# A change to a kernel

A Trainium2 kernel in raw Bass. Each change is traced through the code before it is run; then its result is given, and at the end why.

## The inputs

From the reference program:

~~~python
kernel_name = 'mk_flamingo_gated_d2_seqx_r8_c1a875'
~~~

The reference program's inputs, by name, type and shape:

~~~text
x: float32 [32, 128, 128]
ctx_1024: float32 [32, 128, 128]
g_xattn: float32 [2]
g_ffn: float32 [2]
L0_xattn_Wq: float32 [128, 128]
L0_xattn_bq: float32 [128]
L0_xattn_Wk: float32 [128, 128]
L0_xattn_bk: float32 [128]
L0_xattn_Wv: float32 [128, 128]
L0_xattn_bv: float32 [128]
L0_xattn_Wo: float32 [128, 128]
L0_xattn_bo: float32 [128]
L0_ffn_Wqkv: float32 [6, 128, 3072]
L0_ffn_q_scale: float32 [6, 64]
L0_ffn_k_scale: float32 [6, 64]
L0_ffn_Wo: float32 [6, 1024, 128]
L0_ffn_ln_g: float32 [6, 128]
L0_ffn_ln_b: float32 [6, 128]
L0_ffn_W1: float32 [6, 128, 682]
L0_ffn_b1: float32 [6, 682]
L0_ffn_W2: float32 [6, 341, 128]
L0_ffn_b2: float32 [6, 128]
L1_xattn_Wq: float32 [128, 128]
L1_xattn_bq: float32 [128]
L1_xattn_Wk: float32 [128, 128]
L1_xattn_bk: float32 [128]
L1_xattn_Wv: float32 [128, 128]
L1_xattn_bv: float32 [128]
L1_xattn_Wo: float32 [128, 128]
L1_xattn_bo: float32 [128]
L1_ffn_weight_q: int8 [128, 128]
L1_ffn_weight_scale: float32 [128]
L1_ffn_bias: float32 [128]
~~~

## The kernel

This version passes the check below. Parts that the changes do not touch are left out, as marked.

~~~python
from contextlib import ExitStack
import numpy as np
import concourse.bass as bass
from concourse import mybir
F32 = mybir.dt.float32
BF16 = mybir.dt.bfloat16
I32 = mybir.dt.int32
I8 = mybir.dt.int8
ALU = mybir.AluOpType
ACT = mybir.ActivationFunctionType
X = mybir.AxisListType.X
XY = mybir.AxisListType.XY
P = 128
NB, S, D = 32, 128, 128
GB = 4
GT = GB * S
NG = NB // GB
# ... lines 18 to 21 left out
DEPTH, HD, WIN = 6, 64, 32
HALF = HD // 2
INNER = H * HD
IT = INNER // P
# ... lines 26 to 28 left out
BANKS = 8
BANK = 512
# ... lines 31 to 35 left out
ROUND = 1.5 * 2.0 ** 23
# ... lines 37 to 39 left out
AMAX_EPS = 1e-6
QK_SCALE = 8.0
NEAR = 2 * WIN
# ... lines 43 to 53 left out
def each(n):
    def of(stage):
        def run(u, *more):
            if 0 <= u < n:
                stage(u, *more)
        return run
    return of
def closing(stage):
    def run(u, *more):
        if u % GB == GB - 1:
            stage(u // GB, *more)
    return run
def second(stage):
    def run(u, *more):
        if u % 2 == 1:
            stage(u // 2, *more)
    return run
def opening(stage):
    def run(u, *more):
        if u % GB == 0:
            stage(u // GB, *more)
# ... lines 75 to 80 left out
        self.free = [()] * n
# ... lines 82 to 84 left out
        self.free[i] = taken
def build(nc, dram):
    stack = ExitStack()
    with stack:
        def sb(name, shape, dt=F32, where=stack):
            return where.enter_context(nc.sbuf_tensor(name, shape, dt))
        def sem(name):
            return stack.enter_context(nc.semaphore(name))
        psum = stack.enter_context(nc.psum_tensor("psum", [P, BANKS, BANK], F32))
        pairs = [psum[:, 2 * i:2 * i + 2, :].rearrange("p a n -> p (a n)") for i in range(BANKS // 2)]
        xres = sb("xres", [P, NB, S])
        y = sb("y", [P, NB, S])
        consts = sb("consts", [P, CONSTS])
        ident = consts[:, 0:P]
# ... lines 99 to 111 left out
        def group(t, g):
            return t[:, g * GB:(g + 1) * GB, :].rearrange("p b s -> p (b s)")
# ... lines 114 to 127 left out
        w_scale, f_bias = sb("f_w_scale", [P, D]), sb("f_bias", [P, D])
        w_qkv = sb("w_qkv", [P, NB * S])
        w_o = sb("w_o", [P, IT, D])
# ... lines 131 to 189 left out
            def bank(stage, n):
                return psum[:, bank_of[stage, n], :]
# ... lines 192 to 264 left out
                def mix(b):
                    banks.fill(pe, bank_of["mix", b], (mix_copied, b + 1))
                    pe.wait_ge(vpadded, b + 1)
                    for j in range(4):
                        for c in range(4):
                            mm = pe.matmul(bank("mix", b)[32 * c:32 * c + 32, 0:S], vpad[b % 3][:, P * j + 32 * c:P * j + 32 * c + 32],
                                           expo[b % 2][:, 4 * c + j, :], start=j == 0, stop=j == 3, tile_position=(0, 32 * c))
                    mm.then_inc(mixed, 1)
                @each(NB)
                @opening
                def project_out(g):
                    banks.fill(pe, bank_of["out", g], (gated, g + 1))
                    pe.wait_ge(mix_copied, GB * g + GB)
                    pe.matmul(bank("out", g), w_o[:, :], mixedT[g % 2][:, :], start=True, stop=True).then_inc(out_made, 1)
# ... lines 279 to 359 left out
                def gate_out(g):
                    act.wait_ge(out_made, g + 1)
                    if g >= 2:
                        act.wait_ge(added, g - 1)
                    act.activation(update[g % 2][:, :], bank("out", g), ACT.Identity, bias=gated_b_o[:, :],
                                   scale=gates[:, 0:1]).then_inc(gated, 1)
# ... lines 366 to 420 left out
                def row_maxima(b, half):
                    dve.wait_ge(scored[half], b + 1)
                    if b >= 2:
                        dve.wait_ge(exped[0], b - 1)
                    dve.tensor_reduce(negmax[b % 2][:, 8 * half:8 * half + 8], pairs[2 + half].rearrange("p (h n) -> p h n", h=8),
                                      axis=X, op=ALU.max, negate=True).then_inc(maxed[half], 1)
# ... lines 427 to 440 left out
                def invert(b):
                    dve.wait_ge(exped[0], b + 1)
                    dve.wait_ge(summed, b + 1)
                    dve.reciprocal(total[b % 2][:, :], total[b % 2][:, :]).then_inc(inverted, 1)
# ... lines 445 to 484 left out
                def add_out(g):
                    pool.wait_ge(gated, g + 1)
                    pool.tensor_tensor(group(xres, g), group(xres, g), update[g % 2][:, :], ALU.add).then_inc(added, 1)
# ... lines 488 to 514 left out
        x0_sp, x0_pe, x0_act, x0_dve, x0_pool, queries_made, all_scored, all_mixed, weighed, normed = first_attention()
        local_banks = Banks(BANKS // 2)
        def local_layers(phase):
# ... lines 518 to 561 left out
            mixed, mix_copied, out_made, y_mid = sem("mixed"), sem("mix_copied"), sem("out_made"), sem("y_mid")
            mlp_xs_ready, mean_made, centred_made, mlp_squared = (
                sem("mlp_xs_ready"), sem("mean_made"), sem("centred_made"), sem("mlp_squared"))
            variance_made, spread_logged, rooted, scaled, xn_ready = (
# ... lines 566 to 572 left out
            pair_of, turn = {}, 0
# ... lines 574 to 678 left out
            def pe(pe, onward):
                banks = local_banks
# ... lines 681 to 698 left out
                def transpose_qk(u, part):
# ... lines 700 to 702 left out
                    for t in range(IT):
                        tr = pe.transpose(pairs[i][:, t * S:(t + 1) * S],
# ... lines 705 to 707 left out
                def scores(u):
# ... lines 709 to 712 left out
                    for t in range(IT):
                        for window in range(S // WIN):
                            these = slice(window * WIN, (window + 1) * WIN)
                            near = slice(max(window - 1, 0) * WIN, max(window + 1, 2) * WIN)
                            for j in range(2):
                                rows = slice(HD * j, HD * j + HD)
                                at = j * BANK + t * NEAR
# ... lines 720 to 725 left out
                def mix(u):
# ... lines 727 to 731 left out
                    for t in range(IT // 2):
                        for windows, source in ((slice(0, 2), 0), (slice(2, 3), 1), (slice(3, 4), 2)):
                            for c in range(2):
                                for half in range(2):
                                    rows, cols = slice(HD * half, HD * half + HD), slice(HD * c, HD * c + HD)
# ... lines 737 to 744 left out
                                    at = half * BANK + t * S
# ... lines 746 to 751 left out
                def project_out(n):
                    i, tokens = pair_of["out", n], slice(n % 2 * GT // 2, (n % 2 + 1) * GT // 2)
                    banks.fill(pe, i, (y_mid, n + 1))
                    pe.wait_ge(mix_copied, 2 * n + 2)
                    if n % (2 * NG) == 0:
                        pe.wait_ge(wo_loaded, WO * (n // (2 * NG) + 1))
                    for t in range(IT):
                        mm = pe.matmul(pairs[i][:, 0:GT // 2], w_o[:, t, :], outT[:, t, tokens], start=t == 0, stop=t == IT - 1)
                    mm.then_inc(out_made, 1)
# ... lines 761 to 863 left out
            def act(act, onward):
# ... lines 865 to 973 left out
                def mlp_gelu(g, t):
# ... lines 975 to 979 left out
                    act.activation(gelu[0:n, t, :], pair(f"up{t}", g)[0:n, BANK:BANK + GT], ACT.Gelu,
                                   bias=b_1[0:n, 3 + t:4 + t]).then_inc(gelu_made, 1)
# ... lines 982 to 1058 left out
            def dve(dve, onward):
# ... lines 1060 to 1103 left out
                def row_maxima(u):
                    dve.wait_ge(masked, u + 1)
                    if u >= 2:
                        dve.wait_ge(lowered, u - 1)
                    dve.tensor_reduce(negmax[u % 2][:, :], probs[u % 3][:, :, :], axis=X, op=ALU.max, negate=True).then_inc(maxed, 1)
# ... lines 1109 to 1125 left out
                def add_out(n):
                    g, half = n // 2, slice((n % (2 * NG)) * 2, (n % (2 * NG)) * 2 + 2)
                    y2 = y[:, half, :].rearrange("p b s -> p (b s)")
                    dve.wait_ge(out_made, n + 1)
                    if g >= NG:
                        dve.wait_ge(y_ready, g - NG + 1)
                    dve.wait_ge(xs_ready, g + 1)
                    dve.tensor_tensor(y2, y2, pair("out", n)[:, 0:GT // 2], ALU.add).then_inc(y_mid, 1)
# ... lines 1134 to 1221 left out
            def pool(pool, onward):
# ... lines 1223 to 1240 left out
                def rotate(u, part):
# ... lines 1242 to 1244 left out
                    pool.tensor_tensor(rotated[u % 2][:, part].rearrange("p h (s d) -> p s h d", s=2),
                                       halves(times_cos[part][:, :]), halves(times_sin[part][:, :]), ALU.add).then_inc(rotations[part], 1)
                @each(UNITS)
                def normalise(u, part):
# ... lines 1249 to 1251 left out
                    pool.tensor_tensor(rt, rt, rnorm[u % 2][:, part * H:(part + 1) * H].unsqueeze(2).broadcast_to([P, H, HD]),
                                       ALU.mult).then_inc(normalised[part], 1)
                @each(UNITS)
                @closing
                def mlp_scale(g):
                    pool.wait_ge(rooted, g + 1)
                    pool.tensor_tensor(centred[:, :], centred[:, :], spread[:, :], ALU.mult).then_inc(scaled, 1)
# ... lines 1259 to 1295 left out
            def y_final(engine, g):
                engine.wait_ge(y_ready, NG * (DEPTH - 1) + g + 1)
            return load_first, sp, pe, act, dve, pool, queries_done, y_final
        f0_load, f0_sp, f0_pe, f0_act, f0_dve, f0_pool, queries_done, y_final = local_layers(1)
        def second_attention(phase):
            with ExitStack() as here:
# ... lines 1302 to 1304 left out
                gated_b_o = tile("gated_bo", [P, 1])
                ctx = w_qkv[:, :].rearrange("p (g n) -> p g n", g=NG)
                centred = [tile(f"centred{i}", [P, GT]) for i in range(2)]
                spread = [tile(f"spread{i}", [P, GT]) for i in range(2)]
                queries = [tile(f"queries{i}", [P, GT]) for i in range(2)]
                keys = [tile(f"keys{i}", [P, 4, GT]) for i in range(2)]
                vpad = [tile(f"vpad{i}", [P, 4 * GSTEP]) for i in range(2)]
                ones = tile("ones", [P, 4 * (XPAD + XD)])
                wq = tile("f_wq", [P, D], BF16)
# ... lines 1314 to 1318 left out
                mixedT = [tile(f"mixedT{i}", [P, GT]) for i in range(2)]
                update = [tile(f"update{i}", [P, GT]) for i in range(2)]
                xt = [tile(f"f_xt{i}", [P, GB, D]) for i in range(2)]
                xt_biased = [tile(f"f_xt_biased{i}", [P, GB, D]) for i in range(2)]
                cen = [tile(f"f_cen{i}", [P, GB, D]) for i in range(2)]
                stats = [tile(f"f_stats{i}", [P, GB, 6]) for i in range(2)]
                meanvar = [tile(f"f_meanvar{i}", [P, GB, 2]) for i in range(2)]
                rstd, amax, inv = ([tile(f"f_{n}{i}", [P, GB]) for i in range(2)] for n in ("rstd", "amax", "inv"))
                steps = [tile(f"f_steps{i}", [P, GB, D], BF16) for i in range(2)]
                stepsT = [tile(f"f_stepsT{i}", [P, GT], BF16) for i in range(2)]
                scales = [tile(f"f_scales{i}", [P, GB, D]) for i in range(2)]
                result = [tile(f"f_result{i}", [P, GB, D]) for i in range(2)]
            w_q, w_k, w_v, w_o = x1_w
# ... lines 1332 to 1343 left out
            mixed, den_logged, den_inverted, mix_made = (
                sem("x1_mixed"), sem("x1_den_logged"), sem("x1_den_inverted"), sem("x1_mix_made"))
            out_made, gated, added = sem("x1_out_made"), sem("x1_gated"), sem("x1_added")
            weights_made = sem("f1_weights_made")
            WQ, SCALE, BIAS = 1, 2, 3
            x_turned, x_copied, stat_made, stat_joined = (
                sem("f1_x_turned"), sem("f1_x_copied"), sem("f1_stat_made"), sem("f1_stat_joined"))
            logged, rooted, normed, amax_made, row_scales = (
                sem("f1_logged"), sem("f1_rooted"), sem("f1_normed"), sem("f1_amax_made"), sem("f1_row_scales"))
            AMAX, INV = 1, 2
            quantised = sem("f1_quantised")
            SCALED, ROUNDED, STEPPED = 1, 2, 3
            steps_turned, steps_copied, multiplied = sem("f1_steps_turned"), sem("f1_steps_copied"), sem("f1_multiplied")
            scales_made, x_biased, rescaled, finished = (
# ... lines 1358 to 1374 stand in the diff
                for dst, src in ((w_q[:, :], "x1_wqT"), (w_k[:, :], "x1_wkT"), (w_v[:, :], "x1_wvT"), (w_o[:, :], "x1_woT"),
                                 (b_q, "x1_bq"), (b_k, "x1_bk"), (b_v, "x1_bv"), (b_o, "x1_bo"), (wq8[:, :], "f1_wT")):
                    sp.dma_start(dst, dram[src]).then_inc(loaded, 16)
                sp.dma_start(w_scale[:, :], dram["f1_scale"].partition_broadcast(P)).then_inc(loaded, 16)
                sp.dma_start(f_bias[:, :], dram["f1_bias"].partition_broadcast(P)).then_inc(loaded, 16)
# ... lines 1380 to 1391 stand in the diff
                    banks.free[i] = local_banks.free[i // 2]
                pe.wait_ge(loaded, LOADED)
                banks.fill(pe, 3, (biases_made, 3))
                pe.matmul(psum[:, 3, 0:1], w_o[:, :], b_v, start=True, stop=True).then_inc(out_bias_made, 1)
                @each(NB)
                @opening
                def mean(g):
                    banks.fill(pe, bank_of["mean", g], (ln_centred_made, before + g + 1))
                    pe.wait_ge(residual_added, g + 1)
                    pe.matmul(bank("mean", g), mean_mat[:, :], group(xres, g), start=True, stop=True).then_inc(ln_mean_made, 1)
                @each(NB)
                @opening
                def variance(g):
                    banks.fill(pe, bank_of["variance", g], (ln_logged, before + g + 1))
                    pe.wait_ge(ln_squared, before + g + 1)
                    pe.matmul(bank("variance", g), mean_mat[:, :], spread[g % 2][:, :], start=True, stop=True).then_inc(ln_variance_made, 1)
                @each(NB)
                @opening
                def project_k(g):
                    banks.fill(pe, bank_of["k", g], (biased_dve, DVE_BIASES * g + 2), (biased_act, ACT_BIASES * g + 2))
                    if g == 0:
                        pe.wait_ge(ctx_here, 16)
                    pe.matmul(bank("k", g), w_k[:, :], ctx[:, g, :], start=True, stop=True).then_inc(k_projected, 1)
                @each(NB)
                @opening
                def project_v(g):
                    banks.fill(pe, bank_of["v", g], (v_placed, g + 1))
                    for i in range(GB):
                        mm = pe.matmul(bank("v", g)[:, i * D:(i + 1) * D], ctx[:, g, i * S:(i + 1) * S], w_v[:, :], start=True, stop=True)
# ... lines 1421 to 1423 left out
                def project_q(g):
                    banks.fill(pe, bank_of["q", g], (biased_act, ACT_BIASES * g + 3))
                    pe.wait_ge(ln_scaled, before + g + 1)
                    pe.matmul(bank("q", g), w_q[:, :], group(y, g), start=True, stop=True).then_inc(q_projected, 1)
                @each(NB)
                def scores(b, half):
                    g, cols = b // GB, slice((b % GB) * S, (b % GB + 1) * S)
                    banks.fill(pe, 4 + 2 * half, (exped[half], b + 1))
# ... lines 1432 to 1434 left out
                    for j in range(2):
                        rows = slice(32 * (2 * half + j), 32 * (2 * half + j) + 32)
                        mm = pe.matmul(psum[:, 4 + 2 * half + j, :].rearrange("p (r n) -> p r n", r=4), queries[g % 2][rows, cols],
                                       keys[g % 2][rows, :, cols], start=True, stop=True, tile_position=(rows.start, 0))
                    mm.then_inc(scored[half], 1)
                @each(NB)
                def transpose_weights(b, t):
                    i = bank_of[f"t{t}", b]
                    banks.fill(pe, i, (clipped, TURNS * b + t + 1))
                    pe.wait_ge(normalised[t // 2], b + 1)
                    for r in range(4):
                        tr = pe.transpose(psum[:, i, r * S:(r + 1) * S], expo[b % 2][:, 4 * t + r, :], ident)
                    tr.then_inc(turned, 1)
                @each(NB)
                def mix(b):
                    i, v, at = bank_of["mix", b], vpad[b // GB % 2], (b % GB) * P
                    banks.fill(pe, i, (mix_made, b + 1))
                    pe.wait_ge(clipped, TURNS * (b + 1))
                    pe.wait_ge(v_placed, b // GB + 1)
                    if b == 0:
                        pe.wait_ge(pad_ready, PADS)
                    for j in range(4):
                        for c in range(4):
                            pe.matmul(psum[32 * c:32 * c + 32, i, 0:S], v[:, GT * j + at + 32 * c:GT * j + at + 32 * c + 32],
                                      probsT[b % 2][:, 4 * c + j, :], start=j == 0, stop=j == 3, tile_position=(0, 32 * c))
                    for j in range(4):
                        for c in range(4):
# ... lines 1462 to 1498 stand in the diff
                yield
                variance(0)
                yield
                mean(GB)
                yield
                project_k(0)
                project_v(0)
                yield
                project_q(0)
# ... lines 1508 to 1530 stand in the diff
                def square(g):
                    act.wait_ge(ln_centred_made, before + g + 1)
                    if g >= 2:
                        act.wait_ge(ln_scaled, before + g - 1)
                    act.activation(spread[g % 2][:, :], centred[g % 2][:, :], ACT.Square).then_inc(ln_squared, 1)
                @each(NB)
                @opening
                def root(g):
                    act.wait_ge(ln_variance_made, before + g + 1)
                    act.activation(spread[g % 2][:, :], bank("variance", g), ACT.Ln, bias=eps[:, 0:1]).then_inc(ln_logged, 1)
                    act.wait_ge(ln_logged, before + g + 1)
                    act.activation(spread[g % 2][:, :], spread[g % 2][:, :], ACT.Exp, scale=-0.5).then_inc(ln_rooted, 1)
                @each(NB)
                @opening
                def bias_k(g, j):
# ... lines 1546 to 1549 left out
                    act.activation(keys[g % 2][:, j, :], bank("k", g), ACT.Identity, bias=b_k_part[:, j:j + 1],
                                   scale=head_parts[:, j:j + 1]).then_inc(biased_act, 1)
                @each(NB)
                @opening
                def bias_q(g):
# ... lines 1555 to 1557 left out
                    act.activation(queries[g % 2][:, :], bank("q", g), ACT.Identity, bias=b_q, scale=inv_root).then_inc(biased_act, 1)
                @each(NB)
                @opening
                def place_v(g):
# ... lines 1562 to 1566 left out
                    places = vpad[g % 2][:, :].rearrange("p (j n) -> p j n", j=4)[:, :, 0:GT].rearrange("p j (m r) -> p j m r", r=XPAD)
                    act.copy(places[:, :, :, 0:XD], bank("v", g).rearrange("p (m j d) -> p j m d", j=4, d=XD)).then_inc(v_placed, 1)
                @each(NB)
                def exponentials(b, half):
# ... lines 1571 to 1573 left out
                    for h in range(8 * half, 8 * half + 8):
                        e = act.activation(expo[b % 2][:, h, :], psum[:, 4 + h // 4, (h % 4) * S:(h % 4 + 1) * S], ACT.Exp,
                                           bias=negmax[b % 2][:, h:h + 1], accum_out=total[b % 2][:, h:h + 1])
                    e.then_inc(exped[half], 1)
                @each(NB)
                def invert_sums(b):
                    act.wait_ge(mixed, b + 1)
                    if b >= 2:
                        act.wait_ge(mix_made, b - 1)
# ... lines 1583 to 1621 stand in the diff
                square(GB)
                yield
                root(0)
                yield
# ... lines 1626 to 1628 left out
                bias_k(0, 3)
                yield
                place_v(0)
                bias_q(0)
# ... lines 1633 to 1652 stand in the diff
                @opening
                def residual(g):
                    y_final(dve, g)
                    dve.scalar_tensor_tensor(group(xres, g), group(y, g), gates[:, 2:3], group(xres, g), ALU.mult,
                                             ALU.add).then_inc(residual_added, 1)
                residual(0)
                dve.wait_ge(loaded, LOADED)
                dve.tensor_scalar(b_q, b_q, inv_root, None, ALU.mult).then_inc(biases_made, 1)
                dve.tensor_scalar(b_k_part[:, :], head_parts, b_k, None, ALU.mult).then_inc(biases_made, 1)
                dve.tensor_copy(wq[:, :], wq8[:, :].bitcast(I8)).then_inc(weights_made, 1)
                dve.tensor_scalar(w_scale[:, :], w_scale[:, :], gates[:, 3:4], None, ALU.mult).then_inc(weights_made, 1)
                dve.tensor_scalar(f_bias[:, :], f_bias[:, :], gates[:, 3:4], None, ALU.mult).then_inc(weights_made, 1)
# ... lines 1665 to 1667 left out
                dve.tensor_tensor(gated_b_o[:, :], psum[:, 3, 0:1], b_o, ALU.add).then_inc(biases_made, 1)
                dve.wait_ge(biases_made, 3)
                dve.tensor_tensor(gated_b_o[:, :], gated_b_o[:, :], gates[:, 1:2], ALU.mult).then_inc(biases_made, 1)
# ... lines 1671 to 1673 left out
                def centre(g):
# ... lines 1675 to 1677 left out
                    dve.tensor_tensor(centred[g % 2][:, :], group(xres, g), bank("mean", g), ALU.subtract).then_inc(ln_centred_made, 1)
                @each(NB)
                @opening
                def bias_k(g, j):
# ... lines 1682 to 1684 left out
                    dve.tensor_scalar(keys[g % 2][:, j, :], bank("k", g), head_parts[:, j:j + 1], b_k_part[:, j:j + 1],
                                      ALU.mult, ALU.add).then_inc(biased_dve, 1)
                @each(NB)
                def row_maxima(b, half):
                    dve.wait_ge(scored[half], b + 1)
                    if b >= 2:
                        dve.wait_ge(exped[half], b - 1)
                    dve.tensor_reduce(negmax[b % 2][:, 8 * half:8 * half + 8], pairs[2 + half].rearrange("p (h n) -> p h n", h=8),
                                      axis=X, op=ALU.max, negate=True).then_inc(maxed[half], 1)
                @each(NB)
                def invert(b, half):
                    t8 = total[b % 2][:, 8 * half:8 * half + 8]
                    dve.wait_ge(exped[half], b + 1)
                    dve.reciprocal(t8, t8).then_inc(inverted, 1)
                @each(NB)
                def clip_weights(b, t):
                    dve.wait_ge(turned, TURNS * b + t + 1)
                    if b >= 2:
                        dve.wait_ge(mixed, b - 1)
                    dve.tensor_scalar(probsT[b % 2][:, 4 * t:4 * t + 4, :].rearrange("p h n -> p (h n)"), bank(f"t{t}", b), CLIP_EPS, None,
                                      ALU.max).then_inc(clipped, 1)
                @each(NB)
                def divide_mix(b):
                    g = b // GB
                    dve.wait_ge(den_inverted, b + 1)
                    if g >= 2:
# ... lines 1711 to 1767 stand in the diff
                yield
                bias_k(0, 0)
                bias_k(0, 1)
                residual(2 * GB)
                yield
                residual(3 * GB)
# ... lines 1774 to 1798 stand in the diff
                    pool.memset(t[:, :], 0.0).then_inc(pad_ready, 1)
                pool.wait_ge(pad_ready, PADS - 1)
                pool.memset(ones[:, :].rearrange("p (j n) -> p j n", j=4)[:, :, 0:XD], 1.0).then_inc(pad_ready, 1)
                @each(NB)
                @opening
                def scale(g):
                    pool.wait_ge(ln_rooted, before + g + 1)
                    pool.tensor_tensor(group(y, g), centred[g % 2][:, :], spread[g % 2][:, :], ALU.mult).then_inc(ln_scaled, 1)
                @each(NB)
                def normalise(b, half):
                    heads = slice(8 * half, 8 * half + 8)
# ... lines 1810 to 1868 stand in the diff
        @block.sync
        def _(sp):
            sp.dma_start(xres[:, 0:GB * REST, :].rearrange("p b s -> p (b s)"), dram["xT"][:, 0:REST * GT]).then_inc(x_loaded, 16)
            sp.dma_start(consts[:, :], dram["consts"]).then_inc(consts_loaded, 16)
            sp.dma_start(gates[:, 0:2], dram["g_xattn"].partition_broadcast(P)).then_inc(gates_loaded, 16)
            sp.dma_start(gates[:, 2:4], dram["g_ffn"].partition_broadcast(P)).then_inc(gates_loaded, 16)
# ... lines 1875 to 1897 left out
        def _(dve):
            dve.wait_ge(consts_loaded, 16)
            dve.tensor_copy(ident_bf[:, :], ident).then_inc(masks_ready, 1)
# ... lines 1901 to 1908 left out
        def _(pool):
            pool.memset(mean_mat[:, :], 1.0 / D).then_inc(mean_ready, 1)
# ... lines 1911 to 1916 left out
def shape_constants():
# ... lines 1918 to 1929 left out
    scale = base[None, :] ** power[:, None]
    cos, sin = np.cos(freqs), np.sin(freqs)
    both = []
    for s, e in ((scale, QK_SCALE), (1.0 / scale, 1.0)):
        both += [cos * s * e, cos * s * e, -sin * s * e, sin * s * e]
    parts = (np.arange(P)[:, None] % XPAD // XD == np.arange(4)[None, :])
    return np.concatenate([np.eye(P), band, past] + both + [parts], axis=1).astype(np.float32)
# ... lines 1937 to 1947 left out
def mixed_rows(w):
    heads = [mixed_head(t // (IT // 2), 2 * (t % (IT // 2)) + c) for t in range(IT) for c in range(2)]
    return w.reshape(DEPTH, H, HD, D)[:, heads].reshape(DEPTH, INNER, D)
# ... lines 1951 to 1971 left out
def kernel(**inputs):
# ... lines 1973 to 1976 left out
    dram = {k: nc.dram_tensor(f"in_{k}", v.shape, mybir.dt.from_np(v.dtype), kind="ExternalInput").ap()
            for k, v in arrays.items()}
    dram["out"] = nc.dram_tensor("out", (NB, S, D), F32, kind="ExternalOutput").ap()
    build(nc, dram)
    result = run_bass_kernel_spmd(nc, [{f"in_{k}": v for k, v in arrays.items()}], core_ids=[0])
    return result.results[0]["out"]
~~~

## The check

Each version is built for the chip and then run in the instruction-level simulator with its race detector on. The run must end, and the outputs must be finite and agree with the reference within bounds. A version can fail by a data race, a semaphore race, a deadlock, NaN or inf, wrong values, a read of memory that it has not written, or a refusal by the build. The simulator fills memory that was never written with NaN and refuses most reads of bytes that still belong to an earlier tile.

## Change 1, to the kernel above

~~~diff
--- before.py
+++ after.py
@@ -1358,17 +1358,35 @@
                 sem("f1_scales_made"), sem("f1_x_biased"), sem("f1_rescaled"), sem("f1_finished"))
             stored = [sem(f"f1_stored{i}") for i in range(2)]
             before = 2 * NG
-            FIRST, LAST, EARLY = -18, NB + 16, 18
+            FIRST, EARLY = -18, 18
+            SPLIT, CHUNKS = NG - 1, NG + 1
+            def chunk(g):
+                return range(g * GB, (g + 1) * GB) if g < SPLIT else range(SPLIT * GB + (g - SPLIT) * GB // 2,
+                                                                          SPLIT * GB + (g - SPLIT + 1) * GB // 2)
+            def columns(g):
+                return slice((chunk(g)[0] % GB) * S, (chunk(g)[0] % GB + len(chunk(g))) * S)
+            def chunked(t, g):
+                return t[:, chunk(g)[0]:chunk(g)[-1] + 1, :].rearrange("p b s -> p (b s)")
+            def opening_chunk(stage):
+                def run(b, *more):
+                    if 0 <= b < SPLIT * GB and b % GB == 0:
+                        stage(b // GB, *more)
+                return run
             ROTATING = (("t2", 2, 1), ("out", 6, GB), ("mean", -6, GB), ("t3", 2, 1), ("tx", 9, GB), ("mu", 14, GB), ("t0", 1, 1),
                         ("tq", 13, GB), ("q", -1, GB), ("mix", 2, 1), ("t1", 1, 1), ("k", -3, GB), ("variance", -5, GB),
                         ("v", -2, GB))
             bank_of, turn = {}, 0
-            for step in range(FIRST, LAST):
+            for step in range(FIRST, NB):
                 for stage, lag, every in ROTATING:
                     u = step - lag
                     if 0 <= u < NB and u % every == 0:
                         bank_of[stage, u // every] = turn % 4
                         turn += 1
+            for n, at in enumerate((("t2", 30), ("t3", 30), ("t0", 31), ("t1", 31), ("mix", 30), ("t2", 31), ("t3", 31), ("mix", 31))):
+                bank_of[at] = (turn + n) % 4
+            for n, at in enumerate((("out", 7), ("tx", 6), ("tx", 7), ("out", 8), ("tq", 5), ("mu", 5), ("tx", 8), ("tq", 6), ("mu", 6),
+                                    ("tq", 7), ("mu", 7), ("tq", 8), ("mu", 8))):
+                bank_of[at] = 4 + n % 4
             def bank(stage, n):
                 return psum[:, bank_of[stage, n], :]
             def load_weights(sp):
@@ -1380,12 +1398,12 @@
             def load_ctx(sp):
                 sp.dma_start(w_qkv[:, :], dram["ctxT"]).then_inc(ctx_here, 16)
             def sp(sp):
-                for g in range(NG):
+                for g in range(CHUNKS):
                     sp.wait_ge(finished, g + 1)
-                    sp.dma_start(dram["out"][g * GB:(g + 1) * GB].rearrange("b s d -> s b d"),
-                                 result[g % 2][:, :, :]).then_inc(stored[g % 2], 16)
-                for i in range(2):
-                    sp.wait_ge(stored[i], 16 * (NG // 2))
+                    sp.dma_start(dram["out"][chunk(g)[0]:chunk(g)[-1] + 1].rearrange("b s d -> s b d"),
+                                 result[g % 2][:, 0:len(chunk(g)), :]).then_inc(stored[g % 2], 16)
+                sp.wait_ge(stored[0], 16 * (CHUNKS // 2 + 1))
+                sp.wait_ge(stored[1], 16 * (CHUNKS // 2))
             def pe(pe):
                 banks = Banks(BANKS)
                 for i in range(4):
@@ -1462,37 +1480,31 @@
                             mm = pe.matmul(psum[32 * c:32 * c + 32, i, S:2 * S], ones[:, XPAD * j:XPAD * j + XPAD],
                                            probsT[b % 2][:, 4 * c + j, :], start=j == 0, stop=j == 3, tile_position=(0, 32 * c))
                     mm.then_inc(mixed, 1)
-                @each(NB)
-                @opening
                 def project_out(g):
+                    cols = columns(g)
                     banks.fill(pe, bank_of["out", g], (gated, g + 1))
-                    pe.wait_ge(mix_made, GB * g + GB)
-                    pe.matmul(bank("out", g), w_o[:, :], mixedT[g % 2][:, :], start=True, stop=True).then_inc(out_made, 1)
-                @each(NB)
-                @opening
+                    pe.wait_ge(mix_made, chunk(g)[-1] + 1)
+                    pe.matmul(bank("out", g)[:, 0:len(chunk(g)) * S], w_o[:, :], mixedT[chunk(g)[0] // GB % 2][:, cols], start=True,
+                              stop=True).then_inc(out_made, 1)
                 def transpose_x(g):
                     i = bank_of["tx", g]
                     banks.fill(pe, i, (x_copied, g + 1))
                     pe.wait_ge(added, g + 1)
-                    for n in range(GB):
-                        tr = pe.transpose(psum[:, i, n * S:(n + 1) * S], xres[:, g * GB + n, :], ident)
+                    for n, b in enumerate(chunk(g)):
+                        tr = pe.transpose(psum[:, i, n * S:(n + 1) * S], xres[:, b, :], ident)
                     tr.then_inc(x_turned, 1)
-                @each(NB)
-                @opening
                 def transpose_steps(g):
                     banks.fill(pe, bank_of["tq", g], (steps_copied, g + 1))
                     pe.wait_ge(quantised, 3 * g + STEPPED)
-                    for n in range(GB):
+                    for n in range(len(chunk(g))):
                         tr = pe.transpose(bank("tq", g)[:, n * D // 2:(n + 1) * D // 2].bitcast(BF16), steps[g % 2][:, n, :], ident_bf[:, :])
                     tr.then_inc(steps_turned, 1)
-                @each(NB)
-                @opening
                 def multiply(g):
                     banks.fill(pe, bank_of["mu", g], (rescaled, g + 1))
                     if g == 0:
                         pe.wait_ge(weights_made, WQ)
                     pe.wait_ge(steps_copied, g + 1)
-                    for n in range(GB):
+                    for n in range(len(chunk(g))):
                         mm = pe.matmul(bank("mu", g)[:, n * D:(n + 1) * D], stepsT[g % 2][:, n * S:(n + 1) * S], wq[:, :], start=True, stop=True)
                     mm.then_inc(multiplied, 1)
                 mean(0)
@@ -1508,23 +1520,46 @@
                 yield
                 phase_gate(pe, phase)
                 variance(GB)
-                for step in range(LAST):
+                for step in range(NB):
                     scores(step, 0)
                     transpose_weights(step - 2, 2)
-                    project_out(step - 6)
+                    opening_chunk(project_out)(step - 6)
                     mean(step + 6)
                     transpose_weights(step - 2, 3)
-                    transpose_x(step - 9)
+                    opening_chunk(transpose_x)(step - 9)
                     scores(step, 1)
-                    multiply(step - 14)
+                    opening_chunk(multiply)(step - 14)
                     transpose_weights(step - 1, 0)
-                    transpose_steps(step - 13)
+                    opening_chunk(transpose_steps)(step - 13)
                     project_q(step + 1)
                     mix(step - 2)
                     transpose_weights(step - 1, 1)
                     project_k(step + 3)
                     variance(step + 5)
                     project_v(step + 2)
+                for i in (4, 6):
+                    banks.free[i + 1] = banks.free[i]
+                transpose_weights(NB - 2, 2)
+                transpose_weights(NB - 2, 3)
+                transpose_weights(NB - 1, 0)
+                project_out(7)
+                transpose_weights(NB - 1, 1)
+                transpose_x(6)
+                mix(NB - 2)
+                transpose_weights(NB - 1, 2)
+                transpose_weights(NB - 1, 3)
+                transpose_x(7)
+                mix(NB - 1)
+                project_out(8)
+                transpose_steps(5)
+                multiply(5)
+                transpose_x(8)
+                transpose_steps(6)
+                multiply(6)
+                transpose_steps(7)
+                multiply(7)
+                transpose_steps(8)
+                multiply(8)
             def act(act):
                 @each(NB)
                 @opening
@@ -1583,39 +1618,35 @@
                     act.activation(rden[b % 2][:, :], bank("mix", b)[:, S:2 * S], ACT.Ln).then_inc(den_logged, 1)
                     act.wait_ge(den_logged, b + 1)
                     act.activation(rden[b % 2][:, :], rden[b % 2][:, :], ACT.Exp, scale=-1.0).then_inc(den_inverted, 1)
-                @each(NB)
-                @opening
                 def gate_out(g):
                     act.wait_ge(out_made, g + 1)
                     if g >= 2:
                         act.wait_ge(added, g - 1)
-                    act.activation(update[g % 2][:, :], bank("out", g), ACT.Identity, bias=gated_b_o[:, :],
+                    n = len(chunk(g)) * S
+                    act.activation(update[g % 2][:, 0:n], bank("out", g)[:, 0:n], ACT.Identity, bias=gated_b_o[:, :],
                                    scale=gates[:, 1:2]).then_inc(gated, 1)
-                @each(NB)
-                @opening
                 def copy_x(g):
                     act.wait_ge(x_turned, g + 1)
                     if g >= 2:
                         act.wait_ge(x_biased, g - 1)
                         act.wait_ge(normed, g - 1)
-                    act.copy(xt[g % 2][:, :, :].rearrange("p b d -> p (b d)"), bank("tx", g)).then_inc(x_copied, 1)
-                @each(NB)
-                @opening
+                    n = len(chunk(g))
+                    act.copy(xt[g % 2][:, 0:n, :].rearrange("p b d -> p (b d)"), bank("tx", g)[:, 0:n * S]).then_inc(x_copied, 1)
                 def row_root(g):
                     act.wait_ge(stat_joined, g + 1)
                     if g >= 2:
                         act.wait_ge(normed, g - 1)
-                    act.activation(rstd[g % 2][:, :], meanvar[g % 2][:, :, 1:2].rearrange("p b c -> p (b c)"), ACT.Ln,
+                    n = len(chunk(g))
+                    act.activation(rstd[g % 2][:, 0:n], meanvar[g % 2][:, 0:n, 1:2].rearrange("p b c -> p (b c)"), ACT.Ln,
                                    bias=eps[:, 0:1]).then_inc(logged, 1)
                     act.wait_ge(logged, g + 1)
-                    act.activation(rstd[g % 2][:, :], rstd[g % 2][:, :], ACT.Exp, scale=-0.5).then_inc(rooted, 1)
-                @each(NB)
-                @opening
+                    act.activation(rstd[g % 2][:, 0:n], rstd[g % 2][:, 0:n], ACT.Exp, scale=-0.5).then_inc(rooted, 1)
                 def copy_steps(g):
                     act.wait_ge(steps_turned, g + 1)
                     if g >= 2:
                         act.wait_ge(multiplied, g - 1)
-                    act.copy(stepsT[g % 2][:, :], bank("tq", g)[:, 0:GT // 2].bitcast(BF16)).then_inc(steps_copied, 1)
+                    n = len(chunk(g)) * S
+                    act.copy(stepsT[g % 2][:, 0:n], bank("tq", g)[:, 0:n // 2].bitcast(BF16)).then_inc(steps_copied, 1)
                 queries_done(act)
                 square(0)
                 yield
@@ -1633,20 +1664,34 @@
                 phase_gate(act, phase)
                 act.preload_act_table_set("natural_log_exp_and_others")
                 root(GB)
-                for step in range(LAST):
+                for step in range(NB):
                     exponentials(step, 0)
                     square(step + 6)
-                    copy_steps(step - 13)
+                    opening_chunk(copy_steps)(step - 13)
                     bias_q(step + 1)
                     invert_sums(step - 2)
                     exponentials(step, 1)
                     place_v(step + 2)
-                    row_root(step - 9)
+                    opening_chunk(row_root)(step - 9)
                     bias_k(step + 3, 2)
                     bias_k(step + 3, 3)
                     root(step + 5)
-                    copy_x(step - 8)
-                    gate_out(step - 5)
+                    opening_chunk(copy_x)(step - 8)
+                    opening_chunk(gate_out)(step - 5)
+                gate_out(7)
+                copy_x(6)
+                invert_sums(NB - 2)
+                row_root(6)
+                copy_x(7)
+                invert_sums(NB - 1)
+                row_root(7)
+                gate_out(8)
+                copy_steps(5)
+                copy_x(8)
+                row_root(8)
+                copy_steps(6)
+                copy_steps(7)
+                copy_steps(8)
             def dve(dve):
                 queries_done(dve)
                 @each(NB)
@@ -1711,57 +1756,70 @@
                         dve.wait_ge(out_made, g - 1)
                     dve.tensor_tensor(mixedT[g % 2][:, (b % GB) * S:(b % GB + 1) * S], bank("mix", b)[:, 0:S], rden[b % 2][:, :],
                                       ALU.mult).then_inc(mix_made, 1)
-                @each(NB)
-                @opening
                 def row_stats(g):
                     dve.wait_ge(x_copied, g + 1)
                     if g >= 2:
                         dve.wait_ge(normed, g - 1)
-                    for n in range(GB):
+                    for n in range(len(chunk(g))):
                         st = dve.bn_stats(stats[g % 2][:, n, :], xt[g % 2][:, n, :])
                     st.then_inc(stat_made, 1)
                     dve.wait_ge(stat_made, g + 1)
-                    for n in range(GB):
+                    for n in range(len(chunk(g))):
                         ag = dve.bn_aggr(meanvar[g % 2][:, n, :], stats[g % 2][:, n, :])
                     ag.then_inc(stat_joined, 1)
-                @each(NB)
-                @opening
                 def row_amax(g):
                     dve.wait_ge(normed, g + 1)
                     if g >= 2:
                         dve.wait_ge(scales_made, g - 1)
-                    dve.tensor_reduce(amax[g % 2][:, :], cen[g % 2][:, :, :], axis=X, op=ALU.max,
+                    n = len(chunk(g))
+                    dve.tensor_reduce(amax[g % 2][:, 0:n], cen[g % 2][:, 0:n, :], axis=X, op=ALU.max,
                                       apply_absolute_value=True).then_inc(amax_made, 1)
-                @each(NB)
-                @opening
                 def row_scale(g):
                     dve.wait_ge(amax_made, g + 1)
-                    dve.tensor_scalar(amax[g % 2][:, :], amax[g % 2][:, :], AMAX_EPS, 1.0 / 127.0, ALU.max, ALU.mult).then_inc(row_scales, 1)
+                    n = len(chunk(g))
+                    dve.tensor_scalar(amax[g % 2][:, 0:n], amax[g % 2][:, 0:n], AMAX_EPS, 1.0 / 127.0, ALU.max, ALU.mult).then_inc(row_scales, 1)
                     dve.wait_ge(row_scales, 2 * g + AMAX)
-                    dve.reciprocal(inv[g % 2][:, :], amax[g % 2][:, :]).then_inc(row_scales, 1)
-                @each(NB)
-                @opening
+                    dve.reciprocal(inv[g % 2][:, 0:n], amax[g % 2][:, 0:n]).then_inc(row_scales, 1)
                 def quantise(g):
                     c = cen[g % 2]
                     dve.wait_ge(row_scales, 2 * g + INV)
-                    for n in range(GB):
+                    size = len(chunk(g))
+                    for n in range(size):
                         q = dve.tensor_scalar(c[:, n, :], c[:, n, :], inv[g % 2][:, n:n + 1], ROUND, ALU.mult, ALU.add)
                     q.then_inc(quantised, 1)
                     dve.wait_ge(quantised, 3 * g + SCALED)
-                    dve.tensor_scalar(c[:, :, :], c[:, :, :], ROUND, 127.0, ALU.subtract, ALU.min).then_inc(quantised, 1)
+                    dve.tensor_scalar(c[:, 0:size, :], c[:, 0:size, :], ROUND, 127.0, ALU.subtract, ALU.min).then_inc(quantised, 1)
                     dve.wait_ge(quantised, 3 * g + ROUNDED)
                     if g >= 2:
                         dve.wait_ge(steps_turned, g - 1)
-                    dve.tensor_scalar(steps[g % 2][:, :, :], c[:, :, :], -128.0, None, ALU.max).then_inc(quantised, 1)
-                @each(NB)
-                @opening
+                    dve.tensor_scalar(steps[g % 2][:, 0:size, :], c[:, 0:size, :], -128.0, None, ALU.max).then_inc(quantised, 1)
                 def rescale(g):
                     dve.wait_ge(multiplied, g + 1)
                     dve.wait_ge(scales_made, g + 1)
                     if g >= 2:
                         dve.wait_ge(stored[g % 2], 16 * (g // 2))
-                    dve.tensor_tensor(result[g % 2][:, :, :], bank("mu", g).rearrange("p (b d) -> p b d", b=GB), scales[g % 2][:, :, :],
+                    n = len(chunk(g))
+                    dve.tensor_tensor(result[g % 2][:, 0:n, :], bank("mu", g)[:, 0:n * D].rearrange("p (b d) -> p b d", b=n), scales[g % 2][:, 0:n, :],
                                       ALU.mult).then_inc(rescaled, 1)
+                def add_out(g):
+                    dve.wait_ge(added, g)
+                    dve.wait_ge(gated, g + 1)
+                    dve.tensor_tensor(chunked(xres, g), chunked(xres, g), update[g % 2][:, 0:len(chunk(g)) * S], ALU.add).then_inc(added, 1)
+                def normalise_rows(g):
+                    dve.wait_ge(normed, g)
+                    dve.wait_ge(rooted, g + 1)
+                    if g >= 2:
+                        dve.wait_ge(quantised, 3 * (g - 2) + STEPPED)
+                    for n in range(len(chunk(g))):
+                        c = dve.tensor_scalar(cen[g % 2][:, n, :], xt[g % 2][:, n, :], meanvar[g % 2][:, n, 0:1], rstd[g % 2][:, n:n + 1],
+                                               ALU.subtract, ALU.mult)
+                    c.then_inc(normed, 1)
+                def finish(g):
+                    dve.wait_ge(finished, g)
+                    dve.wait_ge(rescaled, g + 1)
+                    dve.wait_ge(x_biased, g + 1)
+                    n = len(chunk(g))
+                    dve.tensor_tensor(result[g % 2][:, 0:n, :], result[g % 2][:, 0:n, :], xt_biased[g % 2][:, 0:n, :], ALU.add).then_inc(finished, 1)
                 centre(0)
                 yield
                 centre(GB)
@@ -1774,25 +1832,62 @@
                 residual(4 * GB)
                 phase_gate(dve, phase)
                 row_maxima(0, 0)
-                for step in range(LAST):
+                for step in range(NB - 1):
                     clip_weights(step - 2, 2)
                     centre(step + 6)
                     clip_weights(step - 2, 3)
-                    row_scale(step - 11)
-                    rescale(step - 14)
+                    opening_chunk(row_scale)(step - 11)
+                    opening_chunk(rescale)(step - 14)
                     row_maxima(step, 1)
                     clip_weights(step - 1, 0)
                     residual(step + EARLY)
                     invert(step, 0)
-                    row_amax(step - 10)
-                    quantise(step - 11)
-                    row_stats(step - 9)
+                    opening_chunk(row_amax)(step - 10)
+                    opening_chunk(quantise)(step - 11)
+                    opening_chunk(row_stats)(step - 9)
                     divide_mix(step - 2)
                     clip_weights(step - 1, 1)
                     bias_k(step + 3, 0)
                     row_maxima(step + 1, 0)
                     invert(step, 1)
                     bias_k(step + 3, 1)
+                clip_weights(NB - 3, 2)
+                clip_weights(NB - 3, 3)
+                row_maxima(NB - 1, 1)
+                clip_weights(NB - 2, 0)
+                invert(NB - 1, 0)
+                divide_mix(NB - 3)
+                clip_weights(NB - 2, 1)
+                clip_weights(NB - 2, 2)
+                clip_weights(NB - 2, 3)
+                invert(NB - 1, 1)
+                clip_weights(NB - 1, 0)
+                clip_weights(NB - 1, 1)
+                row_stats(6)
+                divide_mix(NB - 2)
+                clip_weights(NB - 1, 2)
+                clip_weights(NB - 1, 3)
+                row_scale(5)
+                quantise(5)
+                row_stats(7)
+                divide_mix(NB - 1)
+                row_amax(6)
+                row_scale(6)
+                rescale(5)
+                add_out(8)
+                quantise(6)
+                row_stats(8)
+                row_amax(7)
+                row_scale(7)
+                normalise_rows(8)
+                rescale(6)
+                quantise(7)
+                row_amax(8)
+                row_scale(8)
+                quantise(8)
+                rescale(7)
+                rescale(8)
+                finish(8)
             def pool(pool):
                 queries_done(pool)
                 for t in (*vpad, ones):
@@ -1810,59 +1905,66 @@
                     pool.wait_ge(inverted, 2 * b + half + 1)
                     pool.tensor_tensor(expo[b % 2][:, heads, :], expo[b % 2][:, heads, :],
                                        total[b % 2][:, heads].unsqueeze(2).broadcast_to([P, 8, S]), ALU.mult).then_inc(normalised[half], 1)
-                @each(NB)
-                @opening
                 def add_out(g):
                     pool.wait_ge(gated, g + 1)
-                    pool.tensor_tensor(group(xres, g), group(xres, g), update[g % 2][:, :], ALU.add).then_inc(added, 1)
-                @each(NB)
-                @opening
+                    pool.tensor_tensor(chunked(xres, g), chunked(xres, g), update[g % 2][:, 0:len(chunk(g)) * S], ALU.add).then_inc(added, 1)
                 def normalise_rows(g):
                     pool.wait_ge(rooted, g + 1)
                     if g >= 2:
                         pool.wait_ge(quantised, 3 * (g - 2) + STEPPED)
-                    for n in range(GB):
+                    for n in range(len(chunk(g))):
                         c = pool.tensor_scalar(cen[g % 2][:, n, :], xt[g % 2][:, n, :], meanvar[g % 2][:, n, 0:1], rstd[g % 2][:, n:n + 1],
                                                ALU.subtract, ALU.mult)
                     c.then_inc(normed, 1)
-                @each(NB)
-                @opening
                 def row_scales_by_weight(g):
                     pool.wait_ge(row_scales, 2 * g + AMAX)
                     if g == 0:
                         pool.wait_ge(weights_made, SCALE)
                     if g >= 2:
                         pool.wait_ge(rescaled, g - 1)
-                    pool.tensor_tensor(scales[g % 2][:, :, :], amax[g % 2][:, :].unsqueeze(2).broadcast_to([P, GB, D]),
-                                       w_scale[:, :].unsqueeze(1).broadcast_to([P, GB, D]), ALU.mult).then_inc(scales_made, 1)
-                @each(NB)
-                @opening
+                    n = len(chunk(g))
+                    pool.tensor_tensor(scales[g % 2][:, 0:n, :], amax[g % 2][:, 0:n].unsqueeze(2).broadcast_to([P, n, D]),
+                                       w_scale[:, :].unsqueeze(1).broadcast_to([P, n, D]), ALU.mult).then_inc(scales_made, 1)
                 def bias_x(g):
                     pool.wait_ge(x_copied, g + 1)
                     if g == 0:
                         pool.wait_ge(weights_made, BIAS)
                     if g >= 2:
                         pool.wait_ge(finished, g - 1)
-                    pool.tensor_tensor(xt_biased[g % 2][:, :, :], xt[g % 2][:, :, :], f_bias[:, :].unsqueeze(1).broadcast_to([P, GB, D]),
+                    n = len(chunk(g))
+                    pool.tensor_tensor(xt_biased[g % 2][:, 0:n, :], xt[g % 2][:, 0:n, :], f_bias[:, :].unsqueeze(1).broadcast_to([P, n, D]),
                                        ALU.add).then_inc(x_biased, 1)
-                @each(NB)
-                @opening
                 def finish(g):
                     pool.wait_ge(rescaled, g + 1)
                     pool.wait_ge(x_biased, g + 1)
-                    pool.tensor_tensor(result[g % 2][:, :, :], result[g % 2][:, :, :], xt_biased[g % 2][:, :, :], ALU.add).then_inc(finished, 1)
+                    n = len(chunk(g))
+                    pool.tensor_tensor(result[g % 2][:, 0:n, :], result[g % 2][:, 0:n, :], xt_biased[g % 2][:, 0:n, :], ALU.add).then_inc(finished, 1)
                 yield
                 scale(0)
                 phase_gate(pool, phase)
-                for step in range(LAST):
+                for step in range(NB):
                     normalise(step, 0)
                     normalise(step, 1)
                     scale(step + 4)
-                    row_scales_by_weight(step - 12)
-                    normalise_rows(step - 9)
-                    finish(step - 15)
-                    add_out(step - 5)
-                    bias_x(step - 12)
+                    opening_chunk(row_scales_by_weight)(step - 12)
+                    opening_chunk(normalise_rows)(step - 9)
+                    opening_chunk(finish)(step - 15)
+                    opening_chunk(add_out)(step - 5)
+                    opening_chunk(bias_x)(step - 12)
+                add_out(7)
+                bias_x(5)
+                normalise_rows(6)
+                bias_x(6)
+                row_scales_by_weight(5)
+                normalise_rows(7)
+                finish(5)
+                bias_x(7)
+                row_scales_by_weight(6)
+                finish(6)
+                bias_x(8)
+                row_scales_by_weight(7)
+                row_scales_by_weight(8)
+                finish(7)
             return load_weights, load_ctx, sp, pe, act, dve, pool
         x1_load_weights, x1_load_ctx, x1_sp, x1_pe, x1_act, x1_dve, x1_pool = second_attention(2)
         block = stack.enter_context(nc.Block())
~~~

### Trace

1. The diff, hunk by hunk.
   - Constants: `LAST` goes. `SPLIT=7, CHUNKS=9`, `chunk`, `columns`, `chunked` and `opening_chunk` come. `bank_of` is built for steps below 32, plus two tail tables over banks 0-3 and 4-7.
   - SP: nine stores from `result[g % 2]`, with final waits on `stored`.
   - PE: out, tx, tq and mu take chunk sizes; the loop ends at 32 and a tail follows.
   - ACT: `gate_out`, `copy_x`, `row_root`, `copy_steps` are sized by chunk; tail.
   - DVE: stats, amax, scale, quantise and rescale are sized by chunk. New `add_out`, `normalise_rows`, `finish`. The loop ends at 31; tail.
   - Pool: chunk sizes, loop to 32, tail without add 8, normalise 8 and finish 8.

2. Chunk arithmetic. Chunks 0..6 are groups of four. Chunk 7 is `range(28+0, 28+2)` and chunk 8 is `range(30, 32)`. `columns(7)` is 0:256 and `columns(8)` is 256:512, both in `mixedT[1]` since 28//4 and 30//4 are 7. `divide_mix(30)` writes 256:384, disjoint from what `project_out(7)` reads. Tiles keep their full size. `bank("tq")[:, 0:n // 2]` with n=256 is 128 fp32 words, or 256 bf16. Shapes agree.

3. Is every stage run exactly once?
   - PE loop: out to 6 (step 30), tx to 5 (29), tq to 4 (29), mu to 4 (30), mix to 29. The tail gives out 7,8; tx 6-8; tq and mu 5-8; mix 30,31; t2/t3 of 30,31; t0/t1 of 31.
   - ACT loop: `gate_out` 6, `copy_x` 5, `row_root` 5, `copy_steps` 4, `invert_sums` 29. The tail has the rest.
   - DVE loop to step 30: stats 5, amax 5, scale 4, quantise 4, rescale 4, clip (28,3) and (29,1), `divide_mix` 28, `row_maxima(31,0)`, invert 30. The tail starts at clip (29,2), scale 5, stats 6, amax 6.
   - Pool loop: add 6, normalise 5, scales 4, bias 4, finish 4. The tail has 7; 6,7; 5-8; 5-8; 5-7, and DVE holds the three stages of chunk 8.
   No gap and no double.

4. Banks 0-3. Step 31 takes turns for t2(29), t3(29), t0(30), mix(29), t1(30). The table then gives t2(30), t3(30), t0(31), t1(31), mix(30), t2(31), t3(31), mix(31), which is PE's issue order. Hence t0(31) takes the bank of mix(29) and waits for `mix_made` 30, issued on DVE before clip (30,1). mix(30) reuses t2(30), t2(31) reuses t3(30), t3(31) reuses t0(31), mix(31) reuses t1(31). Each clip precedes its need.

5. Banks 4-7. The table reads out7:4, tx6:5, tx7:6, out8:7, tq5:4, mu5:5, tx8:6, tq6:7, mu6:4, tq7:5, mu7:6, tq8:7, mu8:4, again in PE's order. Could bank 5 or 7 be overwritten while scores are read? `scores` registers only banks 4 and 6, but `banks.free[i + 1] = banks.free[i]` copies `(exped[0], 32)` to 5 and `(exped[1], 32)` to 7. `exponentials` reads 4,5 for half 0 and 6,7 for half 1. Its negmax input also puts `row_maxima` first; the wait itself is in left-out lines that do not change. The PSUM page of the Trainium skill has a collision per bank and quadrant, so both banks need that release, and both have it.

6. Deadlock, up to the last mix. PE step 31 needs clip (29,3), `row_maxima` and clip (30,0), all early in DVE's tail. Pool's `normalise(31,1)` waits `inverted` 64, met by `invert(31,1)` after clip (30,3). Clip (30,3) needs transposes relying on `normalised[1]` 31 only, already done. Clips of 31 need `mixed` 30, from mix(29). Then tx6 (`added` 7) leads to `copy_x(6)` and `row_stats(6)`. mix(30) follows tx6 and needs clipped 124, done; `invert_sums(30)` then feeds `divide_mix(30)`. tx7 needs `added` 8, the first instruction of Pool's tail, itself fed by `gate_out(7)`. `copy_x(7)` needs `x_biased` 6 from Pool's second. mix(31), `invert_sums(31)` and `divide_mix(31)` follow. No cycle.

7. Deadlock, the rest. out8 has `mix_made` 32. tq5 has `quantised` 18. ACT passes `row_root(7)` and `gate_out(8)` before `copy_steps(5)`; both are fed. `rescale(5)` needs `scales_made` 6, behind Pool's `bias_x(6)`, whose `finished` 5 came in the loop. DVE `add_out(8)` needs `gated` 9, met. tx8 needs `added` 9, and `row_stats(8)` comes after that add. `row_root(8)` gives `rooted` 9 before `normalise_rows(8)`. `rescale(6)` needs mu6 and scales 6; Pool's `finish(5)` before it needs `rescaled` 6, issued. `rescale(7)` needs scales 7, after `finish(6)` and `bias_x(8)` (`finished` 7). `rescale(8)` needs bank 4 at `rescaled` 7 and `scales_made` 9, for which `rescaled` 7 suffices. `finish(8)` waits `finished` 8 from Pool's `finish(7)`. All end.

8. Shared counters: can Pool and DVE increments of one semaphore swap? DVE's `add_out(8)` waits `added` 8, `normalise_rows(8)` waits `normed` 8, `finish(8)` waits `finished` 8. Each is the full total of Pool's increments, so the ninth is always DVE's. Waits below nine cannot be met by it. Closed by those three first lines.

9. Buffer reuse for chunk 8 (slot 0, last chunk 6).
   - `update[0]`: `added` 7 before `gate_out(8)`.
   - `xt[0]`: `x_biased` 7 and `normed` 7.
   - `cen[0]`: `quantised` 3*6+3=21.
   - `amax[0]`: `scales_made` 7.
   - `steps[0]`: `steps_turned` 7. `stepsT[0]`: `multiplied` 7.
   - `scales[0]`: `rescaled` 7. `xt_biased[0]`: `finished` 7.
   - `result[0]`: `stored[0]` 64, the four stores 0,2,4,6.
   The VectorE page of the Trainium skill denies that DRAIN makes a same-engine read-after-write safe. `row_amax(8)` waits `normed` 9, `finish(8)` waits `rescaled` 9, and `rooted` 9 covers `meanvar`. The update of xres blocks 30,31 follows their residual and centre through the query chain to `gated`.

10. Stores. Slot 0 gets five DMAs and the final wait is 16*(4+1)=80; slot 1 gets four and waits 64. A prior store on the same slot is complete before the next, since `rescale` waits for it, so no partial increments mix.

11. Weighing: no fault was found. The riskiest new access is the tail's use of banks 5 and 7, closed by `banks.free[i + 1] = banks.free[i]`; next are DVE's joint increments, closed by their opening waits. The forecast is that the version ends and agrees with the reference.

Verdict before the run: it passes the check (chance of passing: 90 in 100).

### Result

The version passed the check. It also gave the right result on a Trainium2 chip.

## Why change 1 passed

A near version deadlocked:

~~~text
DeadlockException: Deadlock detected!
simulate(): machine quiescent with 10 timeline(s) still parked — deadlock:
  Core 0: PL waits for DVE, DVE waits for PL.
  Core 0: PL is stuck at I-58407 (TensorTensor, kernel.py:1932): f1_finished (Sem247) is 5 and must be >= 6. DVE I-54780 (TensorTensor, kernel.py:1819) would add 1, but comes 28 instructions after I-54733, where DVE is stuck; 3 more instructions would add to it.
  Core 0: DVE is stuck at I-54733 (EventSemaphore, just before kernel.py:1775): f1_normed (Sem237) is 7 and must be >= 8. PL I-58411 (TensorScalarPtr, kernel.py:1913) would add 1, but comes 3 instructions after I-58407, where PL is stuck; 1 more instruction would add to it.
[cut]
~~~

From that version to this one:

~~~diff
--- before.py
+++ after.py
@@ -1803,7 +1803,9 @@
                                       ALU.mult).then_inc(rescaled, 1)
                 def add_out(g):
+                    dve.wait_ge(added, g)
                     dve.wait_ge(gated, g + 1)
                     dve.tensor_tensor(chunked(xres, g), chunked(xres, g), update[g % 2][:, 0:len(chunk(g)) * S], ALU.add).then_inc(added, 1)
                 def normalise_rows(g):
+                    dve.wait_ge(normed, g)
                     dve.wait_ge(rooted, g + 1)
                     if g >= 2:
@@ -1814,4 +1816,5 @@
                     c.then_inc(normed, 1)
                 def finish(g):
+                    dve.wait_ge(finished, g)
                     dve.wait_ge(rescaled, g + 1)
                     dve.wait_ge(x_biased, g + 1)
@@ -1954,10 +1957,10 @@
                 bias_x(6)
                 row_scales_by_weight(5)
-                bias_x(7)
                 normalise_rows(7)
                 finish(5)
+                bias_x(7)
                 row_scales_by_weight(6)
+                finish(6)
                 bias_x(8)
-                finish(6)
                 row_scales_by_weight(7)
                 row_scales_by_weight(8)
~~~

The easiest place to break is the order of Pool's tail. `bias_x(g)` has, for `g >= 2`, `pool.wait_ge(finished, g - 1)` before its add, so `bias_x(7)` needs `finished` at 6 and `bias_x(8)` needs 7. Those counts come from `finish(5)` and `finish(6)`, which Pool itself issues. The Pool loop ends with `finish(4)`, a count of 5. The passing order puts `finish(5)` before `bias_x(7)` and `finish(6)` before `bias_x(8)`.

The near version had `bias_x(7)` ahead of `normalise_rows(7)` and `finish(5)`. The message fits exactly: `f1_finished` is 5 and must be >= 6, so Pool waits for an increment behind itself. DVE then stops where `f1_normed` is 7 and must be >= 8, the wait of `row_amax(7)`, because `normalise_rows(7)` is also behind Pool's stuck instruction. The message names DVE's later `finish(8)` as a possible adder, but the `finish(5)` ahead of it in the count is what Pool lacks. `bias_x(8)` before `finish(6)` would have blocked the same way (not run).

The rule comes from the code and the message: a queue cannot pass a wait whose missing increment stands later on that queue. The three added DVE waits `added, g`, `normed, g` and `finished, g` order DVE's ninth increment after Pool's eight; what happens without them alone was not run.

The trace in hindsight. Steps 6 and 7, the deadlock walk, decided it. Step 7 closes one near-fault with "after `finish(6)` and `bias_x(8)` (`finished` 7)", but never tests `bias_x(7)` against `finish(5)`, the pair that blocked the near version.

Step 6 is false in "PE step 31 needs clip (29,3), `row_maxima` and clip (30,0)". By the printed waits, mix(29) needs `clipped` 120, which is clip (29,3); clip (30,0) makes 121 and is first needed by t3(30) in the tail. The `row_maxima` in DVE's tail is not needed there either: it is `row_maxima(31,1)`, which waits for `scored[1]` 32 from PE step 31 itself, and the row maxima behind the printed bank waits of that step's scores are those of 30, issued in the loop. The outcome is unaffected.

Step 5 leans partly on left-out waits of `exponentials`, and step 9 asserts the xres chain without quoting it. The pass settles the doubts on banks 5 and 7 and on the joint counters.

To carry over. When a loop's lagged stages are unrolled by hand into a tail, check for each wait on a buffer's release that the increment it needs, if made by the same engine, is issued earlier on that queue, as with `finish(5)` before `bias_x(7)`.
